# A change to a kernel

A Trainium2 kernel in raw Bass. Each change is traced through the code before it is run; then its result is given, and at the end why.

## The inputs

From the reference program:

~~~python
kernel_name = 'mk_recurrent_d2_jaxref_r8_87fb24'
~~~

The reference program's inputs, by name, type and shape:

~~~text
L0_attn_x: float32 [4, 256, 256]
L0_attn_Wq: float32 [256, 512]
L0_attn_Wk: float32 [256, 128]
L0_attn_Wv: float32 [256, 128]
L0_attn_Wo: float32 [512, 256]
L0_attn_lambda_q1: float32 [16]
L0_attn_lambda_k1: float32 [16]
L0_attn_lambda_q2: float32 [16]
L0_attn_lambda_k2: float32 [16]
L0_attn_gn_w: float32 [512]
L0_attn_gn_b: float32 [512]
L0_ffn_gate_w: float32 [16, 256]
L0_ffn_w1: float32 [16, 176, 256]
L0_ffn_w2: float32 [16, 256, 176]
L0_ffn_w3: float32 [16, 176, 256]
L0_ffn_sw1: float32 [352, 256]
L0_ffn_sw2: float32 [256, 352]
L0_ffn_sw3: float32 [352, 256]
L1_attn_Wqkv: float32 [768, 256]
L1_attn_bqkv: float32 [768]
L1_attn_Wo: float32 [256, 256]
L1_attn_bo: float32 [256]
L1_ffn_gate_weight: float32 [8, 256]
L1_ffn_w1: float32 [8, 256, 256]
L1_ffn_w2: float32 [8, 256, 256]
~~~

## The kernel

This version passes the check below. Parts that the changes do not touch are left out, as marked.

~~~python
from contextlib import ExitStack
import concourse.bass as bass
from concourse import mybir
import numpy as np
P = 128
ALU = mybir.AluOpType
ACT = mybir.ActivationFunctionType
F32 = mybir.dt.float32
I32 = mybir.dt.int32
U32 = mybir.dt.uint32
BF16 = mybir.dt.bfloat16
AX_X = mybir.AxisListType.X
BATCH, SEQ, D = 4, 256, 256
TILES = BATCH * SEQ // P
HALVES = SEQ // P
KD = D // P
DH = 16
# ... lines 18 to 20 left out
PARTS = 3
STACK = 6 * DH
DEEP = STACK + PARTS
SCALE = DH ** -0.5
E0, SHARED, F0 = 16, 2, 176
EXPERTS0 = E0 + SHARED
FH = F0 // 2
TOP = 2
TOKENS = BATCH * SEQ
SLOT_TILES0 = (TOP * TOKENS + E0 * (P - 1)) // P
# ... lines 31 to 43 stand in the diff
QUAD = 32
QUADS = P // QUAD
UNITS_MAX = 8
ROPE_COLS = HALVES * 2 * DH
# ... lines 48 to 72 left out
        at = C_ROPE + layer * ROPE_COLS
# ... lines 74 to 93 left out
        self.banks, self.full, self.free, self.order, self.at = banks, full, free, [], {}
    def plan(self, key, engine):
        ordinal = 1 + sum(e == engine for e, _ in self.order)
        self.at[key] = len(self.order)
        self.order.append((engine, ordinal))
    def bank(self, key):
        return self.banks[self.at[key] % len(self.banks)]
    def wait_free(self, pe, key):
        before = self.at[key] - len(self.banks)
        if before >= 0:
            engine, ordinal = self.order[before]
            pe.wait_ge(self.free[engine], ordinal)
    def wait_full(self, eng, key):
        eng.wait_ge(self.full, self.at[key] + 1)
    def emptied(self, key):
        engine, ordinal = self.order[self.at[key]]
        return self.free[engine], ordinal
    def wait_drained(self, pe, keys=None):
# ... lines 112 to 115 left out
def program(nc, x_d, consts_d, wqkv0_d, wo0_d, lam_d, gn_d, gate0_d, w13_d, w2_d,
            wqkv1_d, bqkv_d, wo1_d, bo_d, gate1_d, f1a_d, f1b_d, out_d, x0_slots_d, y0_slots_d, x1_slots_d, y1_slots_d):
    with ExitStack() as ctx:
        def sb(name, shape, dt=F32):
            return ctx.enter_context(nc.sbuf_tensor(name, shape, dt))
        def sem(name):
            return ctx.enter_context(nc.semaphore(name))
        banks = [ctx.enter_context(nc.psum_tensor(f"bank{i}", [P, 512], F32)) for i in range(8)]
        class Arena:
            def __init__(self, name, words):
                self.t, self.words, self.at = sb(name, [P, words]), words, 0
            def piece(self, shape, dt=F32):
                n = int(np.prod(shape))
                words = n if dt == F32 else (n + 1) // 2
                assert self.at + words <= self.words, (self.at, words, self.words)
                v = self.t[:, self.at:self.at + words]
                self.at += words
                if dt != F32:
                    v = v.bitcast(dt)
                if len(shape) > 1:
                    names = "abcdef"[:len(shape)]
                    v = v.rearrange(f"p ({' '.join(names)}) -> p {' '.join(names)}", **dict(zip(names, shape)))
                return v
            def restart(self):
                self.at = 0
# ... lines 141 to 146 left out
        ones = sb("ones", [P, P], BF16)
        head_mean = cst[:, C_HEAD:C_HEAD + P]
        odd, even = cst[:, C_ODD:C_ODD + 1], cst[:, C_ODD + 1:C_ODD + 2]
        xnT = sb("xnT", [P, KD, TILES, P])
        xres = sb("xres", [P, TILES, D])
        wqkv = sb("wqkv", [P, KD, 3 * D])
# ... lines 153 to 158 left out
        bqkv, bo = shared[:, 0:3 * D], shared[:, 3 * D:4 * D]
# ... lines 160 to 166 left out
        moe = Arena("moe", EXPERTS0 * KD * (2 * F0 + D))
        w13 = moe.piece([EXPERTS0, KD, 2 * F0])
        w2 = moe.piece([EXPERTS0, 2, D])
        moe.restart()
        f1a = moe.piece([E1, KD, F1])
# ... lines 172 to 184 stand in the diff
        masks = work.piece([C_TABLES - C_KEPT])
        sc0 = wo[:, 0:3, :].rearrange("p c d -> p (c d)").rearrange("p (k n) -> p k n", k=6)
        zeros = wo[:, 3, :]
# ... lines 188 to 203 stand in the diff
        nmax = work.piece([32])
        nmax_r = work.piece([32])
        nparts = work.piece([2, PARTS * 32], BF16)
        nT = work.piece([2, P], BF16)
        work.restart()
        xs = work.piece([4, D])
# ... lines 210 to 219 left out
        ld = {n: sem("ld_" + n) for n in ("tables", "cst", "wqkv", "wo", "gate", "lam", "gn", "bias", "w13", "w2",
# ... lines 221 to 259 left out
        def attention_state(n, maps, kgroups, vheads, vwidth, kof):
# ... lines 261 to 269 left out
            a.st = Ring(banks[4:6], sem(p + "st_full"), act=sem(p + "st_free"))
            a.po = Ring(banks[7:8], sem(p + "po_full"), act=sem(p + "po_free_act"))
            a.valued = sem(p + "valued")
            a.sums_free = sem(p + "sums_free")
            a.onorm = sem(p + "onorm")
            a.stacked = sem(p + "stacked")
            a.nmax = sem(p + "nmax")
            a.rows = [sem(p + "rows0"), sem(p + "rows1")]
            a.ones = sem(p + "ones")
            a.cut = sem(p + "cut")
# ... lines 280 to 350 stand in the diff
                    a.pj.plan((kind, w), "dve")
                elif kind == "out":
                    a.pj.plan(("o", w), "act" if n == 0 else "dve")
# ... lines 354 to 361 stand in the diff
                    a.po.plan(("o", w[0], w[1] // 2), "act")
            return a
        attns = [attention_state(0, 32, 8, 4, 32, lambda m: m // 4),
                 attention_state(1, 16, 16, 16, 16, lambda m: m)]
        def rope_tables(a, half):
# ... lines 367 to 372 left out
            return a.tail[at:at + 1] if at >= 0 else []
        def back_at(n, lag):
            return [t for t in range(TILES) if max(SLOT_TILES0 + 7 + t, SLOT_TILES0 + 4 + 2 * t) + lag == n]
# ... lines 376 to 382 stand in the diff
        def pick_of(a, j):
            at = C_PICK + QUAD * (UNITS_MAX if a.n == 1 and j == 0 else j)
            return cst[:, at:at + QUAD]
        sums = banks[6][:, 0:SEQ]
# ... lines 387 to 418 left out
        def _(sp):
# ... lines 420 to 424 left out
            sp.dma_start(gate[:, :, :], gate0_d).then_inc(ld["gate"], 16)
            sp.dma_start(gate1[:, :, :], gate1_d).then_inc(ld["gate"], 16)
            sp.dma_start(wqkv[:, :, :], wqkv0_d).then_inc(ld["wqkv"], 16)
            sp.dma_start(lamv[:, :, :], lam_d.partition_broadcast(P)).then_inc(ld["lam"], 16)
            sp.dma_start(gn[:, :, :], gn_d).then_inc(ld["gn"], 16)
            sp.dma_start(tables, consts_d[:, C_TABLES:]).then_inc(ld["tables"], 16)
            sp.wait_ge(zeroed, 1)
            for j in range(SLOT_TILES0):
                sp.dma_start(x0_slots_d[j * P:j * P + P, :], zeros).then_inc(filled, 16)
            for j in range(SLOT_TILES1):
# ... lines 435 to 442 stand in the diff
            def maximum_rows(a, tiles):
# ... lines 444 to 456 stand in the diff
            for n in range(SLOT_TILES0 + 5):
                if n < SLOT_TILES0:
                    if n >= 4:
                        m0.xt.wait_full(sp, n - 4)
                    sp.dma_start(xs[:, n % 4, :], x0_slots_d[n * P:n * P + P, :]).then_inc(xs_loaded[n % 4], 16)
                if n >= 5:
                    j = n - 5
                    sp.wait_ge(*m0.dn.emptied(j))
                    sp.dma_start(y0_slots_d[j * P:j * P + P, :], ys[:, j % 4, :]).then_inc(ys_stored[j % 4], 16)
            sp.wait_ge(*a0.pj.emptied(("o", TILES - 1)))
            sp.dma_start(wqkv[:, :, :], wqkv1_d).then_inc(ld["wqkv1"], 16)
            sp.dma_start(wo[:, 0:2, :], wo1_d).then_inc(ld["wo1"], 16)
            sp.dma_start(bqkv, bqkv_d.partition_broadcast(P)).then_inc(ld["bias"], 16)
            sp.dma_start(bo, bo_d.partition_broadcast(P)).then_inc(ld["bias"], 16)
# ... lines 471 to 480 stand in the diff
                    row = e * CAPACITY + at
                    sp.dma_start(y1_slots_d[row:row + n, :], ys1[0:n, e % 2, c, :]).then_inc(ys1_stored[e % 2], 16)
            for i in range(TILES):
# ... lines 484 to 487 left out
        def _(pe):
            def layer_norm(q, xn_t):
                for g in range(TILES // 2):
                    q.tp.wait_free(pe, g)
                    bank = q.tp.bank(g)
                    for u in range(2):
                        i = 2 * g + u
                        pe.wait_ge(q.xn, i + 1)
                        for k in range(KD):
                            mm = nc.tensor.transpose(bank[:, (2 * u + k) * P:(2 * u + k + 1) * P],
                                                     xn_t[:, i, k * P:(k + 1) * P], ident)
                    mm.then_inc(q.tp.full, 1)
            def logits(a):
                pe.wait_ge(ld["gate"], 32)
                norms[a.n].tp.wait_drained(pe)
                key = ("logits", a.n)
                a.pj.wait_free(pe, key)
                experts, weights = ((E0, gate), (E1, gate1))[a.n]
                for i in range(TILES):
                    for k in range(KD):
# ... lines 508 to 523 stand in the diff
                a.pj.wait_free(pe, key)
                for u in range(8):
                    mm = nc.tensor.transpose(bfv(a.pj.bank(key))[0:STACK, u, :],
# ... lines 527 to 537 stand in the diff
                a.s.wait_free(pe, (b, q))
                bank = a.s.bank((b, q))
                n = P * (half + 1)
                view = bank[:, :].rearrange("p (m s) -> p m s", s=n)
                nc.tensor.matmul(view[:, :, half * P:half * P + P], identb[:, :],
# ... lines 543 to 577 stand in the diff
                a.pj.wait_free(pe, key)
                n = PARTS * a.maps
                nc.tensor.transpose(bfv(a.pj.bank(key))[0:n, 0, :], nparts[:, i % 2, 0:n], identb[:, :])\
                    .then_inc(a.pj.full, 1)
            def value(a, b, j):
# ... lines 583 to 589 left out
                probs = [pT[a.st.at[(b, j, u)] % 6] for u in range(3)]
                o0 = c * SEQ if a.n == 0 else 0
                first = a.n == 0 or c == 0
                for keys in range(2):
                    t0 = keys * P
                    moving = [probs[2][:, r * P:r * P + P] if keys else probs[r // 2][:, (r % 2) * SEQ:(r % 2) * SEQ + SEQ]
                              for r in range(QUADS)]
                    for r in range(QUADS):
                        q = QUAD * r
                        mm = nc.tensor.matmul(a.po.bank(key)[q:q + QUAD, o0 + t0:o0 + SEQ], value_columns(a, b, keys, j, r),
# ... lines 600 to 613 left out
                nc.tensor.matmul(a.pj.bank(key)[:, 0:4], head_mean, gn_mv[:, :, 0] if kind == "mean" else gn_vin,
                                 start=True, stop=True).then_inc(a.pj.full, 1)
            def out(a, i):
# ... lines 617 to 621 left out
                for c in range(a.pairs):
                    mm = nc.tensor.matmul(a.pj.bank(key)[:, 0:D], zT[:, c, half * P:half * P + P], wo[:, c, :],
                                          start=(c == 0), stop=(c == a.pairs - 1))
                mm.then_inc(a.pj.full, 1)
            def ranks(a):
# ... lines 627 to 630 left out
                for i in range(TILES + 1):
                    for j in range(min(i + 1, TILES)):
                        mm = nc.tensor.matmul(a.pj.bank(key)[:, i * experts:(i + 1) * experts],
                                              (triu if j == i else ones)[:, :], hot[:, j * experts:(j + 1) * experts],
                                              start=(j == 0), stop=(j == min(i, TILES - 1)))
                mm.then_inc(a.pj.full, 1)
            def down(e):
                for c, (at, n) in enumerate(DN1):
                    m1.dn.wait_free(pe, (e, c))
                    for f in range(2):
                        mm = nc.tensor.matmul(m1.dn.bank((e, c))[0:n, 0:D], gelT[:, e, f, at:at + n],
                                              f1b[:, e, f, :], start=(f == 0), stop=(f == 1))
                        if f == 1:
                            mm.then_inc(m1.dn.full, 1)
# ... lines 645 to 651 stand in the diff
                        scores(a, *w)
                    elif kind == "exp":
                        exp_scores(a, *w)
                    elif kind == "rows":
                        rows(a, w)
# ... lines 657 to 761 left out
        def _(act):
            def copy(dst, src):
                return nc.scalar.activation(dst, src, ACT.Copy)
            def layer_norm(q):
                for g in range(TILES // 2):
                    q.tp.wait_full(act, g)
                    copy(xnT[:, :, 2 * g:2 * g + 2, :].rearrange("p k u t -> p u k t"),
                         q.tp.bank(g)[:, :].rearrange("p (u k t) -> p u k t", u=2, k=KD)).then_inc(q.tp.free["act"], 1)
            def attention(a, steps):
                for kind, w in steps:
                    if kind == "choose":
                        act.wait_ge(norms[a.n].expin, 1)
                        sc = (sc0, sc1)[a.n]
                        nc.scalar.activation(sc[:, 1, :], sc[:, 0, :], ACT.Exp).then_inc(norms[a.n].expd, 1)
# ... lines 776 to 787 stand in the diff
                        if w >= 2:
                            for p in range(2):
                                done = [i for i in range(w - 1) if (i // HALVES) % 2 == p]
                                if done:
                                    act.wait_ge(a.rows[p], 16 * PARTS * len(done))
                        a.pj.wait_full(act, ("rows", w))
# ... lines 794 to 807 stand in the diff
                        if b >= 1:
                            act.wait_ge(a.onorm, a.pairs * (b - 1) + p + 1)
                        a.po.wait_full(act, key)
                        copy(raw_of(a, p), a.po.bank(key)[:, 0:a.wide]).then_inc(a.po.free["act"], 1)
                        if p == a.pairs - 1:
                            if b >= 1:
                                act.wait_ge(a.onorm, a.pairs * b)
                            act.wait_ge(a.valued, a.units * (b + 1))
                            copy(inverse, sums).then_inc(a.sums_free, 1)
                    elif kind == "z":
                        act.wait_ge(a.scaled, w + 1)
                        for c in range(a.pairs):
                            last = nc.scalar.activation(zT[:, c, :], zT[:, c, :], ACT.Identity,
                                                        scale=gn_scale[:, c:c + 1], bias=gn_bias[:, c:c + 1])
# ... lines 822 to 876 left out
        def _(pool):
            nc.gpsimd.memset(zeros, 0.0).then_inc(zeroed, 1)
            nc.gpsimd.memset(ones[:, :], 1.0).then_inc(s_ones, 1)
            nc.gpsimd.memset(minus_half, -0.5).then_inc(s_ones, 1)
            pool.wait_ge(s_ones, 2)
            zero_fill = pool.to_reg(0.0)
            def power(ready, n, done, count, dst, src, width):
                pool.wait_ge(ready, n)
                nc.gpsimd.tensor_tensor(dst, src, minus_half[:, 0:width], ALU.pow).then_inc(done, 1)
                pool.wait_ge(done, count)
            def ones_beside(a):
                if a.n == 1:
# ... lines 889 to 909 stand in the diff
                    elif kind == "send":
                        send(x1_slots_d, slot1_in[:, w:w + 1], xn1[:, w, :], sent1)
                    elif kind == "ranks":
                        pool.wait_ge(filled, 16 * (SLOT_TILES0 + SLOT_TILES1))
                        pool.wait_ge(norms[a.n].routed, 1)
            def send(slots_d, slot, src, done):
# ... lines 916 to 940 left out
        def _(dve):
            chain = [0]
            def link(ins):
                chain[0] += 1
                ins.then_inc(dve_c, 1)
                dve.wait_ge(dve_c, chain[0])
# ... lines 947 to 972 left out
            def logits(a):
# ... lines 974 to 985 left out
            def first_largest(v, over, experts, src, dst):
                link(nc.vector.tensor_reduce(r8a, src, AX_X, ALU.max))
                link(nc.vector.tensor_tensor(dst, src, over(r8a), ALU.is_ge))
                count = iota[:, 0:experts].unsqueeze(1).to_broadcast([P, TILES, experts])
# ... lines 990 to 999 stand in the diff
                    h = DH // 2
                    nc.vector.tensor_tensor(rot_b[:, g0:g1, 0:h], src[:, :, h:DH],
# ... lines 1002 to 1053 stand in the diff
                n = P * (half + 1)
                nc.vector.tensor_reduce(nmax[:, ms[0]:ms[-1] + 1], a.s.bank((b, q))[:, :].rearrange("p (m s) -> p m s", s=n),
                                        AX_X, ALU.max, negate=True).then_inc(a.s.free["dve"], 1)
                last = a.units - 1 if half == 0 else 3 * a.units - 1
                if q != last:
# ... lines 1059 to 1061 left out
                dve.wait_ge(*a.s.emptied((b, q)))
                if i >= 2:
                    a.pj.wait_full(dve, ("rows", i - 2))
                parts = nparts[:, i % 2, 0:PARTS * m].rearrange("p (k m) -> p k m", m=m)
# ... lines 1066 to 1070 left out
            def recip(a, b):
# ... lines 1072 to 1104 left out
                nc.vector.tensor_copy(gn_mean, a.pj.bank(("mean", b))[:, 0:4]).then_inc(a.pj.free["dve"], 1)
# ... lines 1106 to 1111 left out
                nc.vector.tensor_scalar(gn_ve, a.pj.bank(("variance", b))[:, 0:4], EPS, None, ALU.add)\
# ... lines 1113 to 1176 left out
            def slots1(a):
# ... lines 1178 to 1196 left out
                nc.vector.tensor_tensor(slot1_in[:, :], r8a, kept, ALU.add).then_inc(norms[1].routed, 1)
            def rows_out(e):
                for c, (at, n) in enumerate(DN1):
# ... lines 1200 to 1202 left out
                    nc.vector.tensor_copy(ys1[0:n, e % 2, c, :], m1.dn.bank((e, c))[0:n, 0:D]).then_inc(m1.dn.free["dve"], 1)
            def attention(a, steps):
                for kind, w in steps:
# ... lines 1206 to 1212 stand in the diff
                        recip(a, w)
                    elif kind == "norm":
                        norm(a, *w)
                    elif kind == "logits":
                        logits(a)
# ... lines 1218 to 1316 left out
    def kt(a, parts=P):
# ... lines 1318 to 1326 left out
    w1, w3, w2 = f("L0_ffn_w1"), f("L0_ffn_w3"), f("L0_ffn_w2")
    up = np.concatenate([w1, w3], axis=1)
    down = w2.transpose(0, 2, 1)
# ... lines 1330 to 1333 left out
    down = np.concatenate([down, sdown]).reshape(EXPERTS0, 2, FH, D).transpose(2, 0, 1, 3)
# ... lines 1335 to 1356 left out
    slots = [nc.dram_tensor(n, (rows, D), F32, kind="Internal").ap()
             for n, rows in (("x0_slots", SLOT_TILES0 * P), ("y0_slots", SLOT_TILES0 * P),
                             ("x1_slots", SLOTS1 + TOKENS), ("y1_slots", SLOTS1))]
# ... lines 1360 to 1362 left out
~~~

## The check

Each version is built for the chip and then run in the instruction-level simulator with its race detector on. The run must end, and the outputs must be finite and agree with the reference within bounds. A version can fail by a data race, a semaphore race, a deadlock, NaN or inf, wrong values, a read of memory that it has not written, or a refusal by the build. The simulator fills memory that was never written with NaN and refuses most reads of bytes that still belong to an earlier tile.

## Change 1, to the kernel above

~~~diff
--- before.py
+++ after.py
@@ -31,13 +31,16 @@
 E1, F1 = 8, 256
 CAPACITY = 160
 SCHEDULE = (
-    dict(maxima=(2, 1, 1, 3, 4, 4, 4, 5), project1=0, project1_at=2, rotate1=0, rotate1_at=2,
-         parts1=(2, 2, 2, 3, 3), rows0=0, rows1=(8, 0), recip=0, norm=(0, 1, 2, 3), mean=3, variance=4,
-         scale=5, out0=6, out1=7, project0=4, rotate0=4, parts0=(8, 8, 8, 8, 8),
-         choose=(0, 4), ranks=(0, 5), send=(1, 0, 1)),
-    dict(maxima=(2, 1, 6, 3), project1=0, project1_at=0, rotate1=0, rotate1_at=0, parts1=(1, 1, 1, 1), rows0=0,
-         rows1=(4, 2), recip=0, norm=(0, 1), out0=2, out1=3, project0=2, rotate0=2,
-         parts0=(4, 4, 4, 4), choose=(1, 0), ranks=(1, 3), send=(2, 0, 2)),
+    dict(project=((0, 1), (0, 2)), rotate=((0, 2), (0, 3)), split=(1, 1), stack=(1, 1),
+         parts=((2, 1), (2, 2), (2, 3), (3, 1), (3, 2)), next_tile=4, rows=((3, 1), (8, 1)),
+         recip=(1, 1), norm=((2, 2), (3, 2), (4, 2), (5, 2)), mean=(6, 1), variance=(6, 3), scale=(7, 2),
+         out=((7, 3), (8, 1)), logits=(0, 3), choose=(1, 3), ranks=(3, 3),
+         send=tuple((16 + i, 3) for i in range(8)), down=()),
+    dict(project=((0, 1), (0, 2)), rotate=((0, 2), (0, 3)), split=(0, 3), stack=(0, 3),
+         parts=((1, 1), (1, 2), (1, 2), (1, 3)), next_tile=2, rows=((1, 3), (4, 1)),
+         recip=(1, 1), norm=((1, 2), (1, 3)), mean=None, variance=None, scale=None,
+         out=((3, 2), (3, 3)), logits=(0, 3), choose=(1, 3), ranks=(3, 3),
+         send=tuple((8 + i // 2, 3) for i in range(8)), down=(21, 21, 21, 22, 22, 22, 23, 23)),
 )
 SLOTS1 = E1 * CAPACITY
 SLOT_TILES1 = SLOTS1 // P
@@ -172,13 +175,15 @@
         f1b = moe.piece([E1, F1 // P, D])
         s1 = moe.piece([TILES, D])
         xs1 = moe.piece([SLOT_TILES1, D])
+        xn1 = moe.piece([TILES, D])
+        sc1 = moe.piece([6, TILES * E1])
+        third1 = moe.at
         xs1T = moe.piece([KD, SLOTS1])
         gelT = xs1.rearrange("p t d -> p (t d)").rearrange("p (e m t) -> p e m t", e=E1, m=F1 // P)
         ys1 = moe.piece([2, 2, D])
-        xn1 = moe.piece([TILES, D])
-        sc1 = moe.piece([6, TILES * E1])
         y_back1 = moe.piece([TILES, D])
-        work = Arena("work", 21408)
+        padded_here = moe.piece([4 * SEQ])
+        work = Arena("work", 21664)
         work.at = 40 * SEQ + 40 * 6 * DH // 2 + 2 * 40 * DH
         x_in = work.piece([TILES, D])
         xn = xres[:, :, :]
@@ -188,16 +193,22 @@
         tables = shared[:, 0:C_COLS - C_TABLES]
         tally = shared[:, 2 * D:2 * D + SLOT_TILES0 * E0]
         work.restart()
-        qkT = work.piece([2, 40, SEQ], BF16)
+        qk_words = 40 * SEQ // 2
+        work.piece([2 * qk_words])
+        def qk_piece(words, groups):
+            return words[:, 0:groups * SEQ // 2].bitcast(BF16).rearrange("p (g t) -> p g t", t=SEQ)
+        late_w2 = EXPERTS0 - 10
+        qk_homes = ((work.t[:, 0:qk_words], work.t[:, qk_words:2 * qk_words], moe.t[:, moe.words - qk_words:]),
+                    (work.t[:, 0:qk_words], work.t[:, qk_words:2 * qk_words], moe.t[:, third1:third1 + 16 * SEQ]))
+        qkT = [[qk_piece(home, groups) for home in homes] for homes, groups in zip(qk_homes, (40, 32))]
         stack = work.piece([40, 6, DH], BF16)
         rotary = work.piece([2 * 40 * DH])
         rot_a, rot_b = (rotary[:, k * 40 * DH:(k + 1) * 40 * DH].rearrange("p (g d) -> p g d", d=DH) for k in range(2))
         pT = [work.piece([512]) for _ in range(6)]
-        vals0 = work.piece([3, HALVES, 4 * QUAD])
+        vals0 = work.piece([BATCH, HALVES, 4 * QUAD])
         o_raw = work.piece([4 * 512])
         rot_x = o_raw[:, 512:1024].rearrange("p (g d) -> p g d", d=DH)
-        words1 = 40 * SEQ // 2
-        padded1 = [work.t[:, 32 * SEQ // 2:words1], work.t[:, words1 + 32 * SEQ // 2:2 * words1], o_raw[:, 1024:2048]]
+        padded1 = [work.t[:, 16 * SEQ:qk_words], work.t[:, qk_words + 16 * SEQ:2 * qk_words], o_raw[:, 1024:2048], padded_here]
         zT = work.piece([4, SEQ])
         inverse = work.piece([SEQ])
         spread = work.piece([2 * SEQ])
@@ -280,71 +291,68 @@
             a.stat = sem(p + "stat")
             a.gpow, a.z = sem(p + "gpow"), sem(p + "z")
             a.scaled = sem(p + "scaled")
-            a.ones_all = 1 if n == 0 else 1 + len(padded1)
+            a.ones_all = len(qkT[n]) + (len(padded1) if n else 0)
+            a.split = sem(p + "split")
             u = a.units
             queries, keys = list(range(maps // 8)), list(range(maps // 8, a.tgroups))
-            a.order, a.order0 = keys + queries, queries + keys
-            begins = []
-            steps = [("project", 0), ("rotate", 0), ("logits", n)] + [("part", (0, g)) for g in a.order0]
-            for b in range(BATCH + 2):
-                slots = [[[], [], []] for _ in range(u + 1)]
-                c = SCHEDULE[n]
-                if b < BATCH:
-                    slots[c["project1"]][c["project1_at"]] += [("project", 2 * b + 1)]
-                    slots[c["rotate1"]][c["rotate1_at"]] += [("rotate", 2 * b + 1)]
-                    for k, g in enumerate(a.order):
-                        slots[c["parts1"][k]][1] += [("part", (2 * b + 1, g))]
-                    q = 0
-                    for j, count in enumerate(c["maxima"]):
-                        slots[j][1] += [("max", (b, q + k)) for k in range(count)]
-                        if q < u <= q + count:
-                            slots[j + c["rows0"]][2] += [("rows", 2 * b)]
-                        q += count
-                    slots[c["rows1"][0]][c["rows1"][1]] += [("rows", 2 * b + 1)]
-                if b >= 2:
-                    i0, i1 = 2 * b - 4, 2 * b - 3
-                    slots[c["recip"]][2] += [("recip", b - 2)]
-                    for k, j in enumerate(c["norm"]):
-                        slots[j][2] += [("norm", (b - 2, k))]
-                    if n == 0:
-                        slots[c["mean"]][2] += [("mean", b - 2)]
-                        slots[c["variance"]][2] += [("variance", b - 2)]
-                        slots[c["scale"]][2] += [("scale", b - 2), ("z", b - 2)]
-                    slots[c["out0"]][2] += [("out", i0)]
-                    slots[c["out1"]][2] += [("out", i1)]
-                if b == c["choose"][0]:
-                    slots[c["choose"][1]][2] += [("choose", n)]
-                if b == c["ranks"][0]:
-                    slots[c["ranks"][1]][2] += [("ranks", n)]
-                if b + 1 < BATCH:
-                    slots[c["project0"]][2] += [("project", 2 * b + 2)]
-                    slots[c["rotate0"]][2] += [("rotate", 2 * b + 2)]
-                    for k, g in enumerate(a.order0):
-                        slots[c["parts0"][k]][2 if c["parts0"][k] < u else 0] += [("part", (2 * b + 2, g))]
-                if b == c["send"][0]:
-                    for i in range(TILES):
-                        slots[c["send"][1] + i // c["send"][2]][2] += [("send", i)]
-                begins.append(len(steps))
-                for j, (before, maxima, after) in enumerate(slots):
-                    steps += before
-                    if 0 < b <= BATCH and j < u:
-                        steps += [("exp", (b - 1, j))]
-                    if n == 1 and b == BATCH:
-                        steps += [("down", e) for e in range(3 * j, min(3 * j + 3, E1))]
-                    steps += maxima
-                    if 0 < b <= BATCH and j > 0:
-                        steps += [("value", (b - 1, j - 1))]
-                    steps += after
+            a.order = keys + queries
+            c = SCHEDULE[n]
+            slots = [[[], [], [], []] for _ in range((BATCH + 4) * u)]
+            def put(at, step, base=0):
+                slots[base + at[0]][at[1]].append(step)
+            for b in range(BATCH):
+                here = b * u
+                for half in range(HALVES):
+                    i, base = 2 * b + half, here + half * c["next_tile"]
+                    for at, use in zip(c["project"], ("q", "kv")):
+                        put(at, ("project", (i, use)), base)
+                    for at, use in zip(c["rotate"], ("q", "kv")):
+                        put(at, ("rotate", (i, use)), base)
+                    if i == 0:
+                        put(c["logits"], ("logits", n))
+                    put(c["split"], ("split", i), base)
+                    put(c["stack"], ("stack", i), base)
+                    for at, g in zip(c["parts"], a.order):
+                        put(at, ("part", (i, g)), base)
+                    put(c["rows"][half], ("rows", i), here + u)
+                    put(c["out"][half], ("out", i), here + 3 * u)
+                put(c["recip"], ("recip", b), here + 3 * u)
+                for k, at in enumerate(c["norm"]):
+                    put(at, ("norm", (b, k)), here + 3 * u)
+                if n == 0:
+                    put(c["mean"], ("mean", b), here + 3 * u)
+                    put(c["variance"], ("variance", b), here + 3 * u)
+                    put(c["scale"], ("scale", b), here + 3 * u)
+                    put(c["scale"], ("z", b), here + 3 * u)
+            put(c["choose"], ("choose", n))
+            put(c["ranks"], ("ranks", n))
+            for i, at in enumerate(c["send"]):
+                put(at, ("send", i))
+            for e, j in enumerate(c["down"]):
+                put((j, 3), ("down", e))
+            steps, cut = [], None
+            for j, (early, middle, late, last) in enumerate(slots):
+                maxima, exps, values = j - u, j - 2 * u - 1, j - 2 * u - 2
+                if exps == (BATCH - 1) * u:
+                    cut = len(steps)
+                inner = [("max", (maxima // u, 3 * (maxima % u) + k)) for k in range(3)] if 0 <= maxima < BATCH * u else [None] * 3
+                outer = [("exp", (*divmod(exps, u), k)) for k in range(3)] if 0 <= exps < BATCH * u else [None] * 3
+                steps += [*early, outer[0], outer[1], inner[0]]
+                if 0 <= values < BATCH * u:
+                    steps += [("value", divmod(values, u))]
+                steps += [*middle, outer[2], inner[1], *late, inner[2], *last]
+            steps = [step for step in steps[:cut] if step] + ["cut"] + [step for step in steps[cut:] if step]
+            cut = steps.index("cut")
+            steps.remove("cut")
             rest = steps.index(("value", (BATCH - 1, a.units - 1))) + 1
-            start = rest if n == 0 else begins[BATCH]
+            start = rest if n == 0 else cut
             a.started = {"s": [w for kind, w in steps[:start] if kind == "max"],
-                         "st": [(*w, c) for kind, w in steps[:start] if kind == "exp" for c in range(3)],
+                         "st": [w for kind, w in steps[:start] if kind == "exp"],
                          "po": [("o", w[0], w[1] // 2) for kind, w in steps[:start] if kind == "value" and w[1] % 2]}
             a.steps, a.last, a.tail = steps[:start], steps[start:rest], steps[rest:]
             for kind, w in steps:
                 if kind == "project":
-                    a.pj.plan(("q", w), "dve")
-                    a.pj.plan(("kv", w), "dve")
+                    a.pj.plan((w[1], w[0]), "dve")
                 elif kind == "part":
                     a.pj.plan(("t", *w), "act")
                 elif kind in ("mean", "variance", "logits", "ranks"):
@@ -354,8 +362,7 @@
                 elif kind == "max":
                     a.s.plan(w, "dve")
                 elif kind == "exp":
-                    for u in range(3):
-                        a.st.plan((*w, u), "act")
+                    a.st.plan(w, "act")
                 elif kind == "rows":
                     a.pj.plan(("rows", w), "act")
                 elif kind == "value" and w[1] % 2 == 0:
@@ -376,7 +383,7 @@
         def hot_of(n):
             return ((sc0, E0), (sc1, E1))[n][0][:, 5, :].bitcast(BF16)[:, 0:TILES * (E0, E1)[n]]
         def values_of(a, b):
-            kept = vals0[:, b % 3] if a.n == 0 else padded1[b % 3].rearrange("p (h n) -> p h n", h=HALVES)
+            kept = vals0[:, b] if a.n == 0 else padded1[b].rearrange("p (h n) -> p h n", h=HALVES)
             return kept.rearrange("p h (v w) -> p h v w", w=QUAD)
         def value_columns(a, b, keys, j, r):
             return values_of(a, b)[:, keys, j // 2 if a.n == 0 else 4 * j + r, :]
@@ -435,8 +442,7 @@
                 sp.dma_start(x1_slots_d[j * P:j * P + P, :], zeros).then_inc(filled, 16)
             for e in range(0, EXPERTS0, 3):
                 sp.dma_start(w13[:, e:e + 3], w13_d[:, e:e + 3]).then_inc(ld["w13"], 16)
-            for e in range(0, EXPERTS0, 6):
-                sp.dma_start(w2[0:FH, e:e + 6], w2_d[:, e:e + 6]).then_inc(ld["w2"], 16)
+            sp.dma_start(w2[0:FH, 0:late_w2], w2_d[:, 0:late_w2]).then_inc(ld["w2"], 16)
             sp.wait_ge(norms[0].routed, 1)
             sp.wait_ge(filled, 16 * (SLOT_TILES0 + SLOT_TILES1))
             sp.dma_start(wo[:, :, :], wo0_d).then_inc(ld["wo"], 16)
@@ -444,13 +450,16 @@
                 for i in tiles:
                     b, half = divmod(i, HALVES)
                     sp.wait_ge(*a.pj.emptied(("rows", i)))
-                    if b >= 2:
-                        sp.wait_ge(a.st.full, a.st.at[(b - 2, a.units - 1, 2)] + 1)
+                    if b >= 3:
+                        sp.wait_ge(a.st.full, a.st.at[(b - 3, a.units - 1, 2)] + 1)
                     for k in range(PARTS):
-                        sp.dma_start(qkT[STACK + k:STACK + k + 1, b % 2, 0:a.maps, half * P:half * P + P],
+                        sp.dma_start(qkT[a.n][b % 3][STACK + k:STACK + k + 1, 0:a.maps, half * P:half * P + P],
                                      nT[k * a.maps:(k + 1) * a.maps, i % 2, :]).then_inc(a.rows[b % 2], 16)
             maximum_rows(attns[0], range(TILES))
             a0 = attns[0]
+            a0.st.wait_full(sp, (2, a0.units - 1, 2))
+            for e in range(late_w2, EXPERTS0, 5):
+                sp.dma_start(w2[0:FH, e:e + 5], w2_d[:, e:e + 5]).then_inc(ld["w2"], 16)
             a0.st.wait_full(sp, (BATCH - 1, a0.units - 1, 2))
             sp.dma_start(x_again, x_d.rearrange("(t p) d -> p t d", p=P)).then_inc(ld["x2"], 16)
             sp.wait_ge(sent0, 16 * TOP * TILES)
@@ -471,10 +480,10 @@
             m0.dn.wait_full(sp, N0 - 1)
             sp.dma_start(f1a, f1a_d).then_inc(ld["f1"], 16)
             sp.dma_start(f1b, f1b_d).then_inc(ld["f1"], 16)
-            maximum_rows(attns[1], range(TILES - 2))
+            maximum_rows(attns[1], range(TILES - 3))
             sp.wait_ge(sent1, 16 * TILES)
             sp.dma_start(xs1, x1_slots_d[0:SLOTS1, :].rearrange("(t p) d -> p t d", p=P)).then_inc(xs1_loaded, 16)
-            maximum_rows(attns[1], range(TILES - 2, TILES))
+            maximum_rows(attns[1], range(TILES - 3, TILES))
             for e in range(E1):
                 for c, (at, n) in enumerate(DN1):
                     sp.wait_ge(*m1.dn.emptied((e, c)))
@@ -508,16 +517,14 @@
                         mm = nc.tensor.matmul(a.pj.bank(key)[:, i * experts:(i + 1) * experts], xnT[:, k, i, :],
                                               weights[:, k, :], start=(k == 0), stop=(k == KD - 1))
                 mm.then_inc(a.pj.full, 1)
-            def project(a, i):
-                cols = {"q": slice(0, 512), "kv": slice(512, 768)}
-                for use, n in (("q", 512), ("kv", 256)):
-                    key = (use, i)
-                    a.pj.wait_free(pe, key)
-                    for k in range(KD):
-                        mm = nc.tensor.matmul(a.pj.bank(key)[:, 0:n], xnT[:, k, i, :], wqkv[:, k, cols[use]],
-                                              start=(k == 0), stop=(k == KD - 1))
-                        if k == KD - 1:
-                            mm.then_inc(a.pj.full, 1)
+            def project(a, i, use):
+                cols = slice(0, 512) if use == "q" else slice(512, 768)
+                key = (use, i)
+                a.pj.wait_free(pe, key)
+                for k in range(KD):
+                    mm = nc.tensor.matmul(a.pj.bank(key)[:, 0:cols.stop - cols.start], xnT[:, k, i, :], wqkv[:, k, cols],
+                                          start=(k == 0), stop=(k == KD - 1))
+                mm.then_inc(a.pj.full, 1)
             def part(a, i, g):
                 pe.wait_ge(a.stacked, i + 1)
                 key = ("t", i, g)
@@ -527,11 +534,11 @@
                                              stack[:, 8 * g + u].rearrange("p s d -> p (s d)"), identb[:, :])
                 mm.then_inc(a.pj.full, 1)
             def transposed(a, i, m):
-                order = a.order if i % 2 else a.order0
-                last = max(order.index(m // 8), max(order.index(g) for g in range(a.maps // 8, a.tgroups)))
-                pe.wait_ge(*a.pj.emptied(("t", i, order[last])))
+                last = max(a.order.index(m // 8), max(a.order.index(g) for g in range(a.maps // 8, a.tgroups)))
+                pe.wait_ge(*a.pj.emptied(("t", i, a.order[last])))
             def scores(a, b, q):
                 half, ms = max_use(a, q)
+                qk = qkT[a.n][b % 3]
                 transposed(a, 2 * b + half, ms[-1])
                 if half:
                     transposed(a, 2 * b, ms[-1])
@@ -543,35 +550,32 @@
                                  neg_ts[:, :].unsqueeze(1).to_broadcast([P, len(ms), P]),
                                  start=True, stop=False, skip_group_check=True)
                 for u, m in enumerate(ms):
-                    mm = nc.tensor.matmul(view[:, u, :], qkT[0:STACK, b % 2, m, half * P:half * P + P],
-                                          qkT[0:STACK, b % 2, a.maps + a.kof(m), 0:n],
+                    mm = nc.tensor.matmul(view[:, u, :], qk[0:STACK, m, half * P:half * P + P],
+                                          qk[0:STACK, a.maps + a.kof(m), 0:n],
                                           start=False, stop=True, skip_group_check=True)
                     if m == ms[-1]:
                         mm.then_inc(a.s.full, 1)
-            def exp_scores(a, b, j):
-                pe.wait_ge(a.rows[b % 2], 16 * PARTS * HALVES * (b // 2 + 1))
-                pe.wait_ge(a.ones, a.ones_all)
-                for u in range(3):
-                    key = (b, j, u)
-                    a.st.wait_free(pe, key)
-                    bank = a.st.bank(key)
-                    if u < 2:
-                        keys, ms, t0, n = 0, (4 * j + 2 * u, 4 * j + 2 * u + 1), 0, SEQ
-                    else:
-                        keys, ms, t0, n = 1, range(4 * j, 4 * j + 4), P, P
-                    view = bank[:, :].rearrange("p (m t) -> p m t", t=n)
-                    if a.n == 0:
-                        nc.tensor.matmul(view, qkT[0:DEEP, b % 2, a.maps + j, keys * P:keys * P + P],
-                                         qkT[0:DEEP, b % 2, ms[0]:ms[-1] + 1, t0:t0 + n],
-                                         start=True, stop=True).then_inc(a.st.full, 1)
-                        continue
-                    for v, m in enumerate(ms):
-                        mm = nc.tensor.matmul(view[:, v, :],
-                                              qkT[0:DEEP, b % 2, a.maps + a.kof(m), keys * P:keys * P + P],
-                                              qkT[0:DEEP, b % 2, m, t0:t0 + n],
-                                              start=True, stop=True)
-                        if m == ms[-1]:
-                            mm.then_inc(a.st.full, 1)
+            def exp_scores(a, b, j, u):
+                qk = qkT[a.n][b % 3]
+                if u == 0:
+                    pe.wait_ge(a.rows[b % 2], 16 * PARTS * HALVES * (b // 2 + 1))
+                    pe.wait_ge(a.ones, a.ones_all)
+                key = (b, j, u)
+                a.st.wait_free(pe, key)
+                bank = a.st.bank(key)
+                if u < 2:
+                    keys, ms, t0, n = 0, (4 * j + 2 * u, 4 * j + 2 * u + 1), 0, SEQ
+                else:
+                    keys, ms, t0, n = 1, range(4 * j, 4 * j + 4), P, P
+                view = bank[:, :].rearrange("p (m t) -> p m t", t=n)
+                if a.n == 0:
+                    nc.tensor.matmul(view, qk[0:DEEP, a.maps + j, keys * P:keys * P + P],
+                                     qk[0:DEEP, ms[0]:ms[-1] + 1, t0:t0 + n], start=True, stop=True).then_inc(a.st.full, 1)
+                    return
+                for v, m in enumerate(ms):
+                    mm = nc.tensor.matmul(view[:, v, :], qk[0:DEEP, a.maps + a.kof(m), keys * P:keys * P + P],
+                                          qk[0:DEEP, m, t0:t0 + n], start=True, stop=True)
+                mm.then_inc(a.st.full, 1)
             def rows(a, i):
                 pe.wait_ge(a.nmax, i + 1)
                 key = ("rows", i)
@@ -645,7 +649,7 @@
             def attention(a, steps):
                 for kind, w in steps:
                     if kind == "project":
-                        project(a, w)
+                        project(a, *w)
                     elif kind == "part":
                         part(a, *w)
                     elif kind == "max":
@@ -776,12 +780,11 @@
                     elif kind == "part":
                         i, g = w
                         b, half = divmod(i, HALVES)
-                        if b >= 2:
-                            unit = 2 * g + 1 if g < a.maps // 8 else a.units - 1
-                            act.wait_ge(a.st.full, a.st.at[(b - 2, unit, 2)] + 1)
+                        if b >= 3:
+                            act.wait_ge(a.st.full, a.st.at[(b - 3, a.units - 1, 2)] + 1)
                         key = ("t", i, g)
                         a.pj.wait_full(act, key)
-                        copy(qkT[0:STACK, b % 2, 8 * g:8 * g + 8, half * P:half * P + P],
+                        copy(qkT[a.n][b % 3][0:STACK, 8 * g:8 * g + 8, half * P:half * P + P],
                              bfv(a.pj.bank(key))[0:STACK, :, :]).then_inc(a.pj.free["act"], 1)
                     elif kind == "rows":
                         b = w // HALVES
@@ -794,14 +797,12 @@
                         n = PARTS * a.maps
                         copy(nT[0:n, w % 2, :], bfv(a.pj.bank(("rows", w)))[0:n, 0, :]).then_inc(a.pj.free["act"], 1)
                     elif kind == "exp":
-                        for u in range(3):
-                            key = (*w, u)
-                            at = a.st.at[key]
-                            if at >= 6:
-                                act.wait_ge(a.valued, at // 3 - 1)
-                            a.st.wait_full(act, key)
-                            nc.scalar.activation(pT[at % 6], a.st.bank(key)[:, :], ACT.Exp, scale=SCALE)\
-                                .then_inc(a.st.free["act"], 1)
+                        at = a.st.at[w]
+                        if at >= 6:
+                            act.wait_ge(a.valued, at // 3 - 1)
+                        a.st.wait_full(act, w)
+                        nc.scalar.activation(pT[at % 6], a.st.bank(w)[:, :], ACT.Exp, scale=SCALE)\
+                            .then_inc(a.st.free["act"], 1)
                     elif kind == "value" and w[1] % 2:
                         b, p = w[0], w[1] // 2
                         key = ("o", b, p)
@@ -889,21 +890,33 @@
                     for kept in padded1:
                         nc.gpsimd.memset(kept, 0.0).then_inc(a.ones, 1)
                     pool.wait_ge(a.ones, len(padded1))
-                nc.gpsimd.memset(qkT[STACK:P, :, a.maps:a.groups, :], 1.0).then_inc(a.ones, 1)
+                for qk in qkT[a.n]:
+                    nc.gpsimd.memset(qk[STACK:P, a.maps:a.groups, :], 1.0).then_inc(a.ones, 1)
                 pool.wait_ge(a.ones, a.ones_all)
             def attention(a, steps):
                 for kind, w in steps:
                     if kind == "variance":
                         power(*a.pj.emptied((kind, w)), a.gpow, w + 1, gn_rs, gn_ve, 4)
                     elif kind == "exp":
-                        for u in range(3):
-                            key = (*w, u)
-                            maps, n = (2, SEQ) if u < 2 else (4, P)
-                            pool.wait_ge(*a.st.emptied(key))
-                            probs = pT[a.st.at[key] % 6].rearrange("p (m t) -> p m t", t=n)[:, :, 0:P]
-                            nc.gpsimd.affine_select(probs, probs, [[0, maps], [1, P]], ALU.is_ge, zero_fill, base=0,
-                                                    channel_multiplier=-1).then_inc(a.cut, 1)
-                        pool.wait_ge(a.cut, a.st.at[key] + 1)
+                        maps, n = (2, SEQ) if w[2] < 2 else (4, P)
+                        pool.wait_ge(*a.st.emptied(w))
+                        probs = pT[a.st.at[w] % 6].rearrange("p (m t) -> p m t", t=n)[:, :, 0:P]
+                        nc.gpsimd.affine_select(probs, probs, [[0, maps], [1, P]], ALU.is_ge, zero_fill, base=0,
+                                                channel_multiplier=-1).then_inc(a.cut, 1)
+                        if w[2] == 2:
+                            pool.wait_ge(a.cut, a.st.at[w] + 1)
+                    elif kind == "stack":
+                        m, ng = a.maps, a.groups
+                        pool.wait_ge(a.split, w + 1)
+                        nc.gpsimd.tensor_copy(stack[:, 0:m, 1:3, :], stack[:, 0:m, 0:1, :].to_broadcast([P, m, 2, DH]))
+                        nc.gpsimd.tensor_copy(stack[:, m:ng, 3, :], stack[:, m:ng, 0, :])
+                        nc.gpsimd.tensor_copy(stack[:, m:ng, 5, :], stack[:, m:ng, 0, :])
+                        nc.gpsimd.tensor_copy(stack[:, 0:m, 3, :], stack[:, 0:m, 4, :])
+                        nc.gpsimd.tensor_copy(stack[:, m:ng, 1, :], stack[:, m:ng, 4, :])
+                        nc.gpsimd.tensor_tensor(stack[:, 0:m, 5, :], rot_a[:, 0:m, :], stack[:, 0:m, 4, :], ALU.subtract)
+                        nc.gpsimd.tensor_tensor(stack[:, m:ng, 2, :], rot_a[:, m:ng, :], stack[:, m:ng, 4, :], ALU.subtract)\
+                            .then_inc(a.stacked, 1)
+                        pool.wait_ge(a.stacked, w + 1)
                     elif kind == "send" and a.n == 0:
                         for c in range(TOP):
                             send(x0_slots_d, slot0[:, w, c:c + 1], xn[:, w, :], sent0)
@@ -990,10 +1003,9 @@
                 link(nc.vector.tensor_tensor(dst, dst, count, ALU.mult))
                 link(nc.vector.tensor_reduce(r8a, dst, AX_X, ALU.max))
                 link(nc.vector.tensor_tensor(dst, dst, over(r8a), ALU.is_ge))
-            def rotated(a, i):
+            def rotated(a, i, use):
                 b, half = divmod(i, HALVES)
                 cos, sin = rope_tables(a, half)
-                nq = 32 if a.n == 0 else 32
                 def rotate(src, g0, g1):
                     n = g1 - g0
                     nc.vector.tensor_tensor(rot_a[:, g0:g1, :], src, cos.unsqueeze(1).to_broadcast([P, n, DH]), ALU.mult)
@@ -1002,52 +1014,44 @@
                                             sin[:, 0:h].unsqueeze(1).to_broadcast([P, n, h]), ALU.mult)
                     return nc.vector.tensor_tensor(rot_b[:, g0:g1, h:DH], src[:, :, 0:h],
                                                    sin[:, h:DH].unsqueeze(1).to_broadcast([P, n, h]), ALU.mult)
-                a.pj.wait_full(dve, ("q", i))
-                first = a.pj.bank(("q", i))[:, :].rearrange("p (g d) -> p g d", d=DH)
-                if a.n == 0:
-                    rotate(first, 0, nq).then_inc(a.pj.free["dve"], 1)
-                else:
+                key = (use, i)
+                a.pj.wait_full(dve, key)
+                bank = a.pj.bank(key)
+                dst = values_of(a, b)[:, half]
+                if use == "q":
+                    if i:
+                        dve.wait_ge(a.stacked, i)
+                    first = bank[:, :].rearrange("p (g d) -> p g d", d=DH)
+                    if a.n == 0:
+                        rotate(first, 0, 32).then_inc(a.pj.free["dve"], 1)
+                        return
                     nc.vector.tensor_tensor(rot_x, first, bqkv[:, 0:512].rearrange("p (g d) -> p g d", d=DH), ALU.add)\
                         .then_inc(a.pj.free["dve"], 1)
-                    dve.wait_ge(*a.pj.emptied(("q", i)))
-                    link(rotate(rot_x, 0, nq))
-                a.pj.wait_full(dve, ("kv", i))
-                second = a.pj.bank(("kv", i))
-                v0 = 2 * D // 4 if a.n == 0 else 0
-                if a.n == 0:
-                    rotate(second[:, 0:v0].rearrange("p (g d) -> p g d", d=DH), nq, a.groups)
-                if b >= 3:
-                    dve.wait_ge(a.valued, a.units * (b - 2))
-                dst = values_of(a, b)[:, half]
-                if a.n == 0:
-                    nc.vector.tensor_copy(dst, second[:, v0:v0 + D // 2].rearrange("p (v w) -> p v w", w=a.vw))\
+                    dve.wait_ge(*a.pj.emptied(key))
+                    link(rotate(rot_x, 0, 32))
+                elif a.n == 0:
+                    rotate(bank[:, 0:D // 2].rearrange("p (g d) -> p g d", d=DH), 32, a.groups)
+                    nc.vector.tensor_copy(dst, bank[:, D // 2:D].rearrange("p (v w) -> p v w", w=a.vw))\
                         .then_inc(a.pj.free["dve"], 1)
                 else:
                     if i == 0:
-                        dve.wait_ge(a.ones, a.ones_all)
+                        dve.wait_ge(a.ones, len(padded1))
                     def by_parity(x, c, w0):
                         return x.rearrange("p (g c q) w -> p g c q w", g=a.pairs, c=2)[:, :, c, :, w0:w0 + DH]
-                    vals, bias = (x.rearrange("p (v w) -> p v w", w=DH) for x in (second[:, 0:D], bqkv[:, 512:768]))
+                    vals, bias = (x.rearrange("p (v w) -> p v w", w=DH) for x in (bank[:, 0:D], bqkv[:, 512:768]))
                     for c in range(2):
                         last = nc.vector.tensor_tensor(by_parity(dst, c, c * DH), by_parity(vals, c, 0),
                                                        by_parity(bias, c, 0), ALU.add)
                     last.then_inc(a.pj.free["dve"], 1)
+            def split(a, i):
+                ng = a.groups
                 dve.wait_ge(*a.pj.emptied(("kv", i)))
-                ng, m = a.groups, a.maps
                 link(nc.vector.tensor_tensor(rot_a[:, 0:ng, :], rot_a[:, 0:ng, :], rot_b[:, 0:ng, :], ALU.add))
                 if i:
-                    a.pj.wait_full(dve, ("t", i - 1, (a.order if i % 2 == 0 else a.order0)[-1]))
+                    a.pj.wait_full(dve, ("t", i - 1, a.order[-1]))
                 link(nc.vector.tensor_copy(stack[:, 0:ng, 0, :], rot_a[:, 0:ng, :]))
                 link(nc.vector.tensor_tensor(rot_a[:, 0:ng, :], rot_a[:, 0:ng, :], stack[:, 0:ng, 0, :], ALU.subtract))
-                nc.vector.tensor_copy(stack[:, 0:m, 1:3, :], stack[:, 0:m, 0:1, :].to_broadcast([P, m, 2, DH]))
-                link(nc.vector.tensor_copy(stack[:, 0:ng, 4, :], rot_a[:, 0:ng, :]))
-                nc.vector.tensor_copy(stack[:, m:ng, 3, :], stack[:, m:ng, 0, :])
-                nc.vector.tensor_copy(stack[:, m:ng, 5, :], stack[:, m:ng, 0, :])
-                nc.vector.tensor_copy(stack[:, 0:m, 3, :], stack[:, 0:m, 4, :])
-                nc.vector.tensor_copy(stack[:, m:ng, 1, :], stack[:, m:ng, 4, :])
-                nc.vector.tensor_tensor(stack[:, 0:m, 5, :], rot_a[:, 0:m, :], stack[:, 0:m, 4, :], ALU.subtract)
-                nc.vector.tensor_tensor(stack[:, m:ng, 2, :], rot_a[:, m:ng, :], stack[:, m:ng, 4, :], ALU.subtract)\
-                    .then_inc(a.stacked, 1)
+                nc.vector.tensor_copy(stack[:, 0:ng, 4, :], rot_a[:, 0:ng, :]).then_inc(a.split, 1)
             def row_max(a, b, q):
                 half, ms = max_use(a, q)
                 a.s.wait_full(dve, (b, q))
@@ -1206,7 +1210,9 @@
                     if kind == "down":
                         rows_out(w)
                     elif kind == "rotate":
-                        rotated(a, w)
+                        rotated(a, *w)
+                    elif kind == "split":
+                        split(a, w)
                     elif kind == "max":
                         row_max(a, *w)
                     elif kind == "recip":
~~~

### Trace

1. Hunks in order.
 - SCHEDULE: new per-slot placements.
 - Arenas: `xn1` and `sc1` move, `padded_here` is added, `work` goes from 21408 to 21664 words.
 - `qkT` becomes three homes per layer. `vals0` goes from 3 to 4 batches, `padded1` from 3 to 4 pieces.
 - The step builder is rewritten, with new semaphore `a.split`. `st` is planned per (b, j, u). `values_of` drops `% 3`.
 - SP: w2 is split early/late, the rows DMA uses `b % 3`, and the xs1 load moves to after five tiles.
 - PE: project per use, exp per third. ACT: part wait at `b >= 3`.
 - Pool: three ones memsets, and "stack" takes six copies/subtracts off DVE. DVE: rotate per use, split.

2. Arena `moe`: 18*2*(352+256) = 21888 words. Layer 1: f1a 4096, f1b 8192, s1 10240, xs1 12800, xn1 14848, sc1 15232 (`third1`), xs1T 17792, ys1 18816, y_back1 20864, padded_here 21888. It fits exactly.
 `work`: 10240 + 1920 + 1280 + 3072 + 1024 + 2048 + 1024 + 256 + 512 + 64 + 96 + 128 = 21664, exact. SBUF grows by 1 KiB per partition; the named large pieces come near 205000 bytes of roughly 208 KiB, and the constants' size is left out, so the total cannot be formed.

3. Layer 0's third home is words 16768..21888. w2 starts at 12672 with 512 words per expert, so expert 8 starts at 16768 = `late_w2`. Does the late w2 load overwrite live keys? Batch 2 alone uses that home. SP waits `(2, a0.units - 1, 2)` on st.full; PE matmuls complete in program order, as the Trainium skill's TensorE page states, so batch 2's scores and exps have finished reading. DMA count: one early plus `range(8, 18, 5)` = 2, three in all, 48 as with the old three. The ones memset touches partitions 96..127 and w2 only 0..87.

4. Layer 1's third home is 15232..19328, over xs1T, ys1 and the head of y_back1. Batch 2's exps run at j-9 = 8..11, so j = 17..20. `cut` is at j = 21, and "down" steps start at 21. Transposes issued by PE from the cut onward follow batch 2's reads, and a copy into xs1T must follow its transpose. The up phase itself is left out. xn1, live until the sends at slots 8..11, moved below `third1`, as did sc1, so part copies miss them.

5. `padded_here` is 20864..21888, over w2 experts 16 and 17. Can the full-partition memset land while MoE 0 still reads w2? The call of `ones_beside` for layer 1 and its waits are left out. Its older memsets already covered `work` words shared with MoE 0's staging. No printed line shows a fault, and none closes it.

6. Home reuse: batch 3 returns to home 0. ACT waits `a.st.at[(b - 3, a.units - 1, 2)] + 1`. Layer 0's tile 6 parts are at slots 26 and 27 and exp (0,7,2) at slot 24, so the producer step is earlier. The rows DMA carries the same wait. `a.rows[b % 2]` is shared by b and b+2; before emptying rows 4, ACT waits rows[0] >= 96 from tiles 0 and 1, so batch 2's increments cannot meet batch 0's wait.

7. Step order, layer 0 tile 0: project q 0[1], kv 0[2], rotate q 0[2] (put later), rotate kv 0[3], split and stack 1[1], parts 2[1]..3[2]. Tile 1 adds 4 and ends at 7, before maxima at 8. Half 0's last maximum, q=7, is slot 2's second; rows at 3[1]. q=23 ends slot 7; rows 8[1], then exp at the next slot. Layer 1: q=3 opens slot 1, rows 1[3]; q=11 ends slot 3, rows 4[1]. All waits look backward.

8. Does any DVE-released pj key fall between a project and its rotate, breaking the ordinals? Layer 0 projects at slots 0 and 4 mod 8; mean and variance are at 6, ranks at 3, logits after rotate kv. Layer 1 projects at 0 and 2 mod 4; outs at 3. Release order matches plan order. The ring's bank count is left out, but with two banks each needed release precedes its use in the list.

9. Pool takes over stacking. Pool waits `a.split >= w + 1`; split's earlier operations are linked and its last one increments. Does DVE overwrite rot_a while Pool subtracts? `dve.wait_ge(a.stacked, i)` precedes the rotate of q, and kv follows it on DVE. Does split overwrite stack rows that PE still transposes? It waits ("t", i-1, a.order[-1]) full, and every tile now uses `a.order`. Pool's six outputs are disjoint and read only DVE's slots 0 and 4 plus rot_a, so no Pool read depends on a preceding Pool write. Operands are all SBUF. rot_b's reads finish before stacked does.

10. pT: unit k+2's ACT write waits `a.valued >= at // 3 - 1`, which is k+1; value k is emitted a slot earlier. Pool still waits `a.cut` after each third piece. With st's two banks, the third exp needs only the first's ACT release, emitted earlier.

11. Removed `a.valued` wait in rotate: `vals0[:, b]` and `padded1[b]` have four homes for four batches, so no home is reused. `ones_all` is 3 for layer 0 and 3+4 = 7 for layer 1; Pool waits 4 before the qk memsets, so DVE's wait of 4 names just the padded pieces.

12. Recip (1,1) comes after value (b, u-1) in slot 3u+1. inverse is refilled only after `a.onorm`. Layer 0's tail keeps eleven steps: recip, four norms, mean, variance, scale, z, two outs.

13. SP, layer 1: rows 0..4 end at slot 13, sends at slots 8..11, rows 5 at slot 16. The sent1 wait therefore precedes rows 5 without a cycle.

14. No fault follows from the printed lines. The riskiest new access is Pool's reading of rot_a and stack, closed by `pool.wait_ge(a.split, w + 1)` and `dve.wait_ge(a.stacked, i)`. The residual doubt is the `padded_here` memset against w2 reads, then the SBUF total. The forecast is a pass.

Verdict before the run: it passes the check (chance of passing: 75 in 100).

### Result

The version passed the check.

## Why change 1 passed

A near version failed with a data race:

~~~text
RaceCondition: Single-core race (core 0)
READ(work) without proper synchronization with prior op WRITE(work) which is DVE instruction #762, but this READ is only synchronized with DVE instructions through #761.
Prior Instruction I-9146 : DVE TensorTensor wait:S[a1_stacked]>=7 out=[dt.float32@work_set+18048:[[21664, 128], [1, 512]]] in=[dt.float32@bank1_set:[[512, 128], [1, 512]], dt.float32@shared_set:[[1024, 128], [1, 512]]] op=AluOpType.add  update:S[a1_pj_free_dve]++1
[cut]
~~~

From that version to this one:

~~~diff
--- before.py
+++ after.py
@@ -40,5 +40,5 @@
          parts=((1, 1), (1, 2), (1, 2), (1, 3)), next_tile=2, rows=((1, 3), (4, 1)),
          recip=(1, 1), norm=((1, 2), (1, 3)), mean=None, variance=None, scale=None,
-         out=((2, 2), (2, 3)), logits=(0, 3), choose=(1, 3), ranks=(3, 3),
+         out=((3, 2), (3, 3)), logits=(0, 3), choose=(1, 3), ranks=(3, 3),
          send=tuple((8 + i // 2, 3) for i in range(8)), down=(21, 21, 21, 22, 22, 22, 23, 23)),
 )
~~~

The tightest place is the count by which layer 1's DVE releases `pj` banks. `plan` gives each key an ordinal in step order, and `a.pj.emptied(key)` returns that count, with the engine's one release counter, for a wait. This holds only if DVE releases keys in the planned order. The rule comes from the code.

A `q` key is planned at "project" but released at "rotate", so no other DVE key may be planned and released in between. In layer 1, `next_tile=2` puts tile 7 at slot 14: q is projected in list 1, and kv projected and q rotated in list 2. With `out=((3, 2), (3, 3))`, batch 0's outs fall in slot 15, after both rotations.

The near version had `((2, 2), (2, 3))`, which is slot 14. Batch 0's `put` runs first, so out 0 stands after project q 7 but before its rotation. If q 7 has ordinal N, out 0's release brings the counter to N. `dve.wait_ge(*a.pj.emptied(key))` is then met by out 0's release and does not wait for the add into `rot_x`. The message fits: the unsynchronised write is a DVE TensorTensor add at work+18048, which is `rot_x`, with `a1_stacked` >= 7, so tile 7. The reader is cut; likely it is `rotate(rot_x, 0, 32)`.

On a chip. No chip run of this version is shown, and a pass in the simulator leaves that open.

The trace in hindsight. The forecast was right. Step 8 decided it: it asked whether a DVE-released `pj` key falls between a project and its rotate, and placed layer 1's projects at 0 and 2 mod 4 and its outs at 3. The last step nevertheless ranked the Pool hand-over as riskiest.

Two counts are false. Step 1: "takes six copies/subtracts"; the "stack" branch has seven, five copies and two subtracts. Step 9: "Pool's six outputs"; likewise seven. They are still disjoint.

Steps 2, 4, 5 and 8 met left-out lines. The pass settles that the SBUF total fits the build, and that the simulator found no race for the `padded_here` memset over w2 experts 16 and 17.

To carry over. When a schedule change moves steps around a ring whose release counts follow plan order, check that no key released by the same engine is planned after another key and released before it.
